# A change to a kernel

A Trainium2 kernel in raw Bass. Each change is traced through the code before it is run; then its result is given, and at the end why.

## The inputs

From the reference program:

~~~python
kernel_name = 'mk_adaln_d1_jaxref_r8_7c14a1'
~~~

The reference program's inputs, by name, type and shape:

~~~text
L0_attn_x: float32 [8, 512, 128]
L0_attn_A: float32 [64, 64]
L0_attn_Bw: float32 [64, 128]
L0_attn_Bb: float32 [64]
L0_attn_Cw: float32 [128, 64]
L0_attn_Cb: float32 [128]
L0_attn_Dw: float32 [128, 128]
L0_attn_Db: float32 [128]
L0_attn_W_ih: float32 [384, 128]
L0_attn_b_ih: float32 [384]
L0_attn_W_hh: float32 [384, 128]
L0_attn_b_hh: float32 [384]
L0_attn_proj_w: float32 [128, 128]
L0_attn_proj_b: float32 [128]
L0_attn_gate_w: float32 [2, 128]
L0_attn_gate_b: float32 [2]
L0_ffn_gate_w: float32 [8, 128]
L0_ffn_w1: float32 [8, 128, 512]
L0_ffn_b1: float32 [8, 512]
L0_ffn_w2: float32 [8, 512, 128]
L0_ffn_b2: float32 [8, 128]
L0_c: float32 [8, 128]
L0_wmod: float32 [128, 768]
~~~

## The kernel

This version passes the check below. Parts that the changes do not touch are left out, as marked.

~~~python
import concourse.bass as bass
from concourse import mybir
from contextlib import ExitStack
F32 = mybir.dt.float32
BF16 = mybir.dt.bfloat16
I32 = mybir.dt.int32
U32 = mybir.dt.uint32
ALU = mybir.AluOpType
ACT = mybir.ActivationFunctionType
AX = mybir.AxisListType
P = 128
B = 8
T = 16
NT = 32
SSM = 64
E = 8
FC = 4
EPS = 1e-5
BANK = 512
R_WIDE, N_WIDE, Z_WIDE, S_WIDE = 16, 32, 32, 128
HW = 32
KB = 3
W_HH, W_IH, W_B, W_DG = 0, 3 * P, 6 * P, 7 * P
W_PROJ = W_DG + P + 2
W_ROUTE = W_PROJ + P
W_MOD = W_ROUTE + E
W_ALL = W_MOD + 6 * P
BI_ALL = 2 * P + 2
CB_N, CB_IH, CB_HH = 0, 2, 5
CB_ALL = 8
C_ID, C_SCORE = 0, P
C_ALL = C_SCORE + E
Y_S, Y_G, Y_R = 0, P, P + 2
SEED_STEPS = 6
BIAS_STEPS = 9
SIZE = [6, 7, 7, 6, 5]
NG = len(SIZE)
FIRST = [sum(SIZE[:k]) for k in range(NG)]
GMAX = max(SIZE)
SMAX = GMAX + E - 1
SLOT0 = [sum(SIZE[:k]) + k * (E - 1) for k in range(NG + 1)]
NSLOT = SLOT0[NG]
ORDER = [("slot", n) for n in range(SLOT0[NG - 1])]
for i in range(SIZE[-1] + E - 1):
    ORDER.append(("slot", SLOT0[NG - 1] + i))
    if i % 4 == 3 and i // 4 < 2:
        ORDER.append(("expert", i // 4))
ORDER += [("expert", e) for e in range(sum(what == "expert" for what, _ in ORDER), E)]
SLOT_OF = {i: n for i, (what, n) in enumerate(ORDER) if what == "slot"}
EXPERT_OF = {i: n for i, (what, n) in enumerate(ORDER) if what == "expert"}
DISPATCH_STEPS = 10
PLACE_STEPS = 5
BLOCKS = -(-(E * GMAX + E - 1) // FC) * FC
NBUF = 7
ND = 4
RING = 12
W_EXP = 2 * FC * P + FC + P
ENDED = (2, 2, 0, 0, 0, 0, 0, 0, 0, 1, 1, 0, 0, 0, 1, 0)
NEXT = (0, 0, 0, 0, 0, 0, 0, 1, 1, 0, 0, 1, 1, 1, 0, 0)
ROOM = 2
def taken(u):
    return (ENDED[u % T] if u >= T else 0) + (NEXT[u % T] if u < (NT - 1) * T else 0)
def group_of_tile(j):
    return max(k for k in range(NG) if FIRST[k] <= j)
def group_of_slot(n):
    return max(k for k in range(NG) if SLOT0[k] <= n)
def last_tile(k):
    return FIRST[k] + SIZE[k] - 1
NS = FIRST[-1] + SIZE[-1]
def place_at(j, n):
    if n < 2:
        return (j + 2) * T - 1
    return (j + 2) * T + (n - 2 if j + 2 < NT else 0)
def dispatch_at(k, n):
    at = (last_tile(k) + 2) * T
    return at + (2 + n if at < NT * T else 1 + n // 3)
def scatter_at(j):
    return (j + 2) * T + (4 if j + 2 < NT else 0)
def rows_at(k):
    return dispatch_at(k, DISPATCH_STEPS - 1) + 1
def schedule():
    at, u, used = {}, 0, 0
    def room(u):
        if u >= NT * T:
            return 3 if u < NT * T + T else 2
        return ROOM - taken(u)
    for k in range(NG):
        first, end = SLOT0[k], SLOT0[k + 1] if k < NG - 1 else len(ORDER)
# ... lines 89 to 100 left out
        for i, what in enumerate(todo):
# ... lines 102 to 108 left out
UNITS = schedule()
Y_STEP = {SLOT_OF[i]: u for u, what in UNITS.items() for kind, i, second in what
          if kind == "B" and second and i in SLOT_OF}
Y_AT = {u: n for n, u in Y_STEP.items()}
def final_steps():
    gather, final, u, f = {}, {}, 0, 0
    for k in range(NG):
        done = Y_STEP[SLOT0[k + 1] - 1]
        for i in range(SIZE[k]):
            u = max(u + 1, done + 4)
            if u < NT * T:
                u += (9 - u) % (T if k < 2 else T // 2)
            if u >= NT * T:
                u = max(u, gather[FIRST[k] + i - 1] + 5 if FIRST[k] + i else 0, NT * T + 9)
            gather[FIRST[k] + i] = u
            f = max(f + 1, u + (6 if u < NT * T else 12))
            final[FIRST[k] + i] = f
    return gather, final
GATHER_AT, FINAL_AT = final_steps()
TAIL = NT * T + 1
U_END = max(max(FINAL_AT.values()), max(UNITS)) + 4
def adaln_kernel(nc, x, silu_in, weights, ssm_weights, w1, b1, w2, b2, col_bias, bias_a, bias_b,
                 bias_const, const, out):
    ctx = ExitStack()
    with ctx:
        def sb(name, shape, dt=F32):
            return ctx.enter_context(nc.sbuf_tensor(name, shape, dt))
        def bank(name):
            return ctx.enter_context(nc.psum_tensor(name, [P, 512], F32))
        def sem(name):
            return ctx.enter_context(nc.semaphore(name))
# ... lines 140 to 202 left out
        order_i = sb("order_i", [P, P], I32)
        before = sb("before", [P, P], BF16)
# ... lines 205 to 207 left out
        block_row = sb("block_row", [P, E, GMAX])
        ones_e = sb("ones_e", [P, E])
        onehot = sb("onehot", [P, NT, E], BF16)
# ... lines 211 to 214 left out
        n_slots = sb("n_slots", [P, E])
        end_slot = sb("end_slot", [P, E])
        pos_f = sb("pos_f", [P, 1])
        pos = sb("pos", [P, NT], U32)
        passed = sb("passed", [P, SMAX, E])
        ended = sb("ended", [P, SMAX, E])
        expert_f = sb("expert_f", [P, SMAX])
        first_f = sb("first_f", [P, SMAX])
        block_f = sb("block_f", [P, SMAX])
        expert = sb("expert", [P, NG, SMAX], I32)
        place = sb("place", [P, NG, SMAX], I32)
        xs_sb = sb("xs_sb", [P, NBUF, P])
        xT = sb("xT", [P, 2, P])
        hid_a = sb("hid_a", [P, 2, P])
        hid_b = sb("hid_b", [P, 2, P])
        y_sb = sb("y_sb", [P, NBUF, P])
        yg = sb("yg", [P, 4, P])
        fin_g = sb("fin_g", [P, P])
        o_sb = sb("o_sb", [P, 2, P])
        gate = sb("gate", [P, E])
        acc = sb("acc", [P, P])
        nr_bank = [bank("nr_bank0"), bank("nr_bank1")]
        z_bank, s_bank = bank("z_bank"), bank("s_bank")
        hid_bank = [bank("hid_bank_a"), bank("hid_bank_b")]
        y_bank = bank("y_bank")
        work = bank("work")
        rows = [nc.dram_tensor(f"rows{g}", (BLOCKS * P, P), F32) for g in range(3)]
        c_loaded, s_loaded, m_loaded = sem("c_loaded"), sem("s_loaded"), sem("m_loaded")
        x0_loaded, w_loaded, x_loaded = sem("x0_loaded"), sem("w_loaded"), sem("x_loaded")
        bias_loaded = sem("bias_loaded")
        bias_step, ones_set, ws_cleared = sem("bias_step"), sem("ones_set"), sem("ws_cleared")
        ct_sig_done, ct_done, ct_ready = sem("ct_sig_done"), sem("ct_done"), sem("ct_ready")
        mod_filled, mod_taken, mod_copied, mod_step, mod_ready = (
            sem("mod_filled"), sem("mod_taken"), sem("mod_copied"), sem("mod_step"), sem("mod_ready"))
        s_ready, bank_filled, w_all_loaded = sem("s_ready"), sem("bank_filled"), sem("w_all_loaded")
        state_zeroed, zeros_set, ring_cleared = sem("state_zeroed"), sem("zeros_set"), sem("ring_cleared")
        h_hist_ready, s_hist_ready = sem("h_hist_ready"), sem("s_hist_ready")
# ... lines 252 to 266 left out
        route_step, prob_done, onehot_ready = sem("route_step"), sem("prob_done"), sem("onehot_ready")
        iota_set, tables_set = sem("iota_set"), sem("tables_set")
        rank_filled, placed, dispatch = sem("rank_filled"), sem("placed"), sem("dispatch")
        rows_zeroed = [sem(f"rows_zeroed{g}") for g in range(3)]
        scattered, xs_loaded = [sem(f"scattered{g}") for g in range(3)], [sem(f"xs_loaded{b}") for b in range(NBUF)]
        wx_loaded = [sem(f"wx_loaded{b}") for b in range(NBUF)]
        y_stored = [sem(f"y_stored{b}") for b in range(NBUF)]
        yg_loaded = [sem(f"yg_loaded{b}") for b in range(4)]
        x_filled, xT_ready = sem("x_filled"), sem("xT_ready")
        w1a_ready, w1b_ready, relu_a_ready, relu_b_ready = (
            sem("w1a_ready"), sem("w1b_ready"), sem("relu_a_ready"), sem("relu_b_ready"))
        gate_ready, acc_step = sem("gate_ready"), sem("acc_step")
        w2_done, y_ready, fin_step, o_ready, stored = (
            sem("w2_done"), sem("y_ready"), sem("fin_step"), sem("o_ready"),
            [sem("stored0"), sem("stored1")])
        def ge(eng, s, n):
            if n > 0:
                eng.wait_ge(s, n)
        def exists(tile):
            return 0 <= tile < NT
        def steps(step):
            for u in range(U_END):
                step(u, u // T, u // T % 2, u % T)
        def below(n, b, m):
            return len(range(b, n, m)) if n > b else 0
        def r_cols(q, t, width=B):
            return nr_bank[1 - q][:, 2 * P + t * B:2 * P + t * B + width]
        def n_pairs(q, t, width=B):
            return nr_bank[q][:, 2 * t * B:2 * (t * B + width)].rearrange("p (b k) -> p b k", k=2)
        def h_of(q, t, width=B):
            return h_ring[:, q, t, 0:3 * width].rearrange("p (b m) -> p b m", m=3)[:, :, 2]
        def scan_data(pq, pt):
            return h_ring[:, pq, pt, 1:1 + 3 * B]
        def blocks(k):
            return rows[k % 3].ap().rearrange("(s p) d -> p s d", p=P)
        def bias1(i, chunk):
            if i in EXPERT_OF:
                return w_all[:, EXPERT_OF[i], 2 * FC * P + chunk:2 * FC * P + chunk + 1]
            return bx1[:, SLOT_OF[i] % NBUF, chunk:chunk + 1]
        def dense_y(e):
            return (nr_bank[0], nr_bank[1], z_bank, s_bank)[e % ND][:, 0:P]
        def z_cols(g, width=B):
            at = g % (2 * T) * B
            return z_bank[:, at:at + width]
        def s_cols(g, rows=P, width=B):
            at = g % (2 * T) * B
            return s_bank[0:rows, at:at + width]
# ... lines 314 to 318 left out
        def _(eng):
# ... lines 320 to 335 left out
            def zero_rows(g):
                eng.dma_start(rows[g].ap().rearrange("(p s r) d -> p s (r d)", p=P, r=FC),
                              zeros[:, :].unsqueeze(1).to_broadcast([P, BLOCKS // FC, BANK])
                              ).then_inc(rows_zeroed[g], 16)
            zero_rows(0)
            block_of = {}
            def load_expert(n):
                k, b = group_of_slot(n), n % NBUF
                s = n - SLOT0[k]
                ge(eng, y_ready, n - NBUF + 1)
                eng.wait_ge(dispatch, DISPATCH_STEPS * (k + 1))
                if n == 0:
                    eng.wait_ge(w_all_loaded, 64)
                e = eng.value_load(expert[0:1, k, s:s + 1], min_val=0, max_val=E - 1)
                eng.dma_start(wx[:, b:b + 1, :], w_all[:, bass.ds(e, 1), :]).then_inc(wx_loaded[b], 16)
                if s == 0:
                    eng.wait_ge(scattered[k % 3], 16 * sum(SIZE[i] for i in range(k % 3, k + 1, 3)))
                at = block_of[n] = eng.value_load(place[0:1, k, s:s + 1], min_val=0, max_val=BLOCKS - 1)
                eng.dma_start(xs_sb[:, b:b + 1, :], blocks(k)[:, bass.ds(at, 1), :]).then_inc(xs_loaded[b], 16)
            def store_y(n):
                k, b = group_of_slot(n), n % NBUF
                ge(eng, y_ready, n + 1)
                at = block_of.pop(n, None)
                eng.dma_start(blocks(k)[:, bass.ds(at, 1), :], y_sb[:, b:b + 1, :]).then_inc(y_stored[b], 16)
            load_at = {}
            for n in range(NSLOT):
                k = group_of_slot(n)
                at = rows_at(k)
                if n >= NBUF:
                    at = max(at, Y_STEP[n - NBUF] + 1)
                load_at.setdefault(at, []).append(n)
            def step(u, c, q, t):
                if t == 0 and c in (2, 6):
                    ge(eng, h_ready, u)
                    zero_rows(1 if c == 2 else 2)
                if u - 1 in Y_AT and u - 1 < TAIL:
                    store_y(Y_AT[u - 1])
                for n in load_at.get(u, []):
                    load_expert(n)
                for j in range(NS):
                    if u == FINAL_AT[j] + 3 and FINAL_AT[j] < TAIL:
                        ge(eng, o_ready, j + 1)
                        eng.dma_start(out[:, j * P:(j + 1) * P], o_sb[:, j % 2, :]).then_inc(stored[j % 2], 16)
            steps(step)
            for q in range(2):
                eng.wait_ge(stored[q], 16 * NT // 2)
        @block.gpsimd
        def _(eng):
# ... lines 384 to 391 left out
            eng.memset(s_ring[:, 0, :, :], 0.0).then_inc(state_zeroed, 1)
            nc.gpsimd.iota(order_i[:, :], [[1, P]], base=0, channel_multiplier=-1).then_inc(iota_set, 1)
            nc.gpsimd.iota(count_i[:, :], [[1, 16]], base=0, channel_multiplier=0).then_inc(iota_set, 1)
            nc.gpsimd.iota(block_i[:, :], [[P, E * GMAX]], base=0, channel_multiplier=0).then_inc(iota_set, 1)
            eng.wait_ge(zeros_set, 3)
            def rstd(j, mv, ve, rs, step, ve_done, ready):
                ge(eng, step, 3 * j + 2)
                ge(eng, ready, j)
                nc.gpsimd.tensor_tensor(ve[:, :], mv[:, 1:2], eps[:, :], ALU.add).then_inc(ve_done, 1)
                ge(eng, ve_done, j + 1)
                nc.gpsimd.tensor_tensor(rs[:, :], ve[:, :], half[:, :], ALU.pow).then_inc(ready, 1)
            def index(tensor, j):
                return bass.IndirectOffsetOnAxis(ap=tensor[:, j:j + 1], axis=0)
            def scatter(j):
                k = group_of_tile(j)
                if j == FIRST[k]:
                    eng.wait_ge(rows_zeroed[k % 3], 16)
                    if k >= 3:
                        for b in range(4):
                            ge(eng, yg_loaded[b], 16 * below(FIRST[k - 2], b, 4))
                eng.wait_ge(placed, PLACE_STEPS * (j + 1))
                nc.gpsimd.indirect_dma_start(rows[k % 3].ap(), index(pos, j),
                                             h2_ring[:, j % RING, :], None).then_inc(scattered[k % 3], 16)
            def gather(j):
                k = group_of_tile(j)
                for b in range(NBUF):
                    ge(eng, y_stored[b], 16 * below(SLOT0[k + 1], b, NBUF))
                ge(eng, o_ready, j - 3)
                nc.gpsimd.indirect_dma_start(yg[:, j % 4, :], None,
                                             rows[k % 3].ap(), index(pos, j)).then_inc(yg_loaded[j % 4], 16)
            rstd(0, mv1, ve1, rs1, ln1_step, ve1_done, rs1_ready)
            def step(u, c, q, t):
                if t == 1 and exists(c + 1):
                    rstd(c + 1, mv1, ve1, rs1, ln1_step, ve1_done, rs1_ready)
                if t == 6 and exists(c - 1):
                    rstd(c - 1, mv2, ve2, rs2, ln2_step, ve2_done, rs2_ready)
                for j in range(NS):
                    if u == scatter_at(j):
                        ge(eng, h_ready, min(u, NT * T))
                        scatter(j)
                    if u == GATHER_AT[j]:
                        ge(eng, h_ready, min(u, NT * T))
                        gather(j)
            steps(step)
        @block.scalar
        def _(eng):
            eng.dma_start(w_sb[:, W_MOD:], weights[:, W_MOD:]).then_inc(m_loaded, 16)
            eng.wait_ge(zeros_set, 1)
            def clear(ring, first, end, width):
                nc.scalar.copy(ring[:, 1, first:end, :], zeros[:, 0:width].unsqueeze(1).to_broadcast(
                    [P, end - first, width])).then_inc(ring_cleared, 1)
            clear(h_ring, 0, 8, 3 * HW)
            eng.wait_ge(c_loaded, 16)
# ... lines 445 to 449 left out
            def pre_transposed(j, q):
                ge(eng, h1T_filled, j + 1)
                nc.scalar.copy(h1T[:, q, :], work[:, 0:P]).then_inc(h1T_ready, 1)
            def seed_r(q):
                nc.scalar.copy(r_cols(q, 0, P), r_seed[:, :]).then_inc(r_seeded, 1)
            def seed_z(q):
                nc.scalar.copy(z_bank[:, q * P:(q + 1) * P], z_seed[:, :]).then_inc(z_seeded, 1)
            def seed_s(q):
                nc.scalar.copy(s_bank[:, q * P:(q + 1) * P], s_seed[:, :]).then_inc(s_seeded, 1)
            def exponentials(j):
                ge(eng, ld_ready, j + 1)
                ge(eng, onehot_ready, j)
                nc.scalar.activation(sp[:, :], ld[:, :], ACT.Sigmoid).then_inc(sp_ready, 1)
                nc.scalar.activation(sn[:, :], ld[:, :], ACT.Sigmoid, scale=-1.0).then_inc(sp_ready, 1)
            def seed_n_part(q, part):
                half = slice(part * P, (part + 1) * P)
                nc.scalar.copy(nr_bank[q][:, half], n_seed[:, half]).then_inc(n_seeded, 1)
            def leave_psum(kind, i):
                if kind == "X":
                    n = SLOT_OF[i]
                    ge(eng, x_filled, n + 1)
                    nc.scalar.copy(xT[:, n % 2, :], hid_bank[0][:, P:2 * P]).then_inc(xT_ready, 1)
                else:
                    h = kind == "C"
                    ge(eng, w1a_ready, 2 * i + h + 1)
                    nc.scalar.activation(hid_a[:, h, :], hid_bank[0][:, 0:P], ACT.Relu,
                                         bias=bias1(i, 2 * h)).then_inc(relu_a_ready, 1)
            def step(g, c, q, t):
# ... lines 478 to 531 left out
                                             scale=g_sb[:, 1:2]).then_inc(yr_ready, 1)
                    if t == 9:
                        ge(eng, h2T_filled, j + 1)
                        nc.scalar.copy(h2T[:, 1 - q, :], work[:, 0:P]).then_inc(h2T_ready, 1)
                if exists(c + 1) and t == 7:
                    pre_transposed(c + 1, 1 - q)
                for kind, n, second in UNITS.get(g, [])[0:1]:
                    if not second and kind in "XAC":
                        leave_psum(kind, n)
                if g - 1 in Y_AT and g - 1 >= TAIL:
                    n = Y_AT[g - 1]
                    k = group_of_slot(n)
                    s = n - SLOT0[k]
                    ge(eng, y_ready, n + 1)
                    ge(eng, dispatch, DISPATCH_STEPS * (k + 1))
                    at = eng.value_load(place[0:1, k, s:s + 1], min_val=0, max_val=BLOCKS - 1)
                    eng.dma_start(blocks(k)[:, bass.ds(at, 1), :], y_sb[:, n % NBUF:n % NBUF + 1, :]
                                  ).then_inc(y_stored[n % NBUF], 16)
                for j in range(NS):
                    if g == FINAL_AT[j] + 3 and FINAL_AT[j] >= TAIL:
                        store_out(j)
            def store_out(j):
                ge(eng, o_ready, j + 1)
                eng.dma_start(out[:, j * P:(j + 1) * P], o_sb[:, j % 2, :]).then_inc(stored[j % 2], 16)
            eng.wait_ge(seed_step, SEED_STEPS)
            ge(eng, mod_copied, 1)
            seed_r(0)
# ... lines 559 to 569 left out
        def _(eng):
            nc.vector.memset(h_ring[:, 1, T - 1, :], 0.0).then_inc(state_zeroed, 1)
            nc.vector.memset(h_ring[:, 0, :, :], 0.0).then_inc(state_zeroed, 1)
            eng.wait_ge(ct_sig_done, 1)
            nc.vector.tensor_tensor(ct_sig[:, :], ct_sig[:, :], ct_sb[:, :], ALU.mult).then_inc(ct_done, 1)
            eng.wait_ge(ct_done, 1)
            nc.vector.tensor_copy(ct_tok[:, :].rearrange("p (t b) -> p t b", b=B),
                                  ct_sig[:, :].unsqueeze(1).to_broadcast([P, T, B])).then_inc(ct_ready, 1)
            def layer_norm(j, st, mv, rs, xc, scale, shift, out, step, rs_ready, ready, part):
                xs = x_sb[:, j * P:(j + 1) * P]
                if part == 0:
# ... lines 581 to 584 left out
                if part == 2:
                    ge(eng, step, 3 * j + 2)
                    nc.vector.scalar_tensor_tensor(out=xc[:, :], in0=xs, scalar=mv[:, 0:1], in1=scale,
                                                   op0=ALU.subtract, op1=ALU.mult).then_inc(step, 1)
                if part == 3:
                    ge(eng, step, 3 * j + 3)
                    ge(eng, rs_ready, j + 1)
                    nc.vector.scalar_tensor_tensor(out=out, in0=xc[:, :], scalar=rs[:, 0:1], in1=shift,
                                                   op0=ALU.mult, op1=ALU.add).then_inc(ready, 1)
            def pre(j, part):
                if part == 3:
                    ge(eng, h1T_filled, j)
                layer_norm(j, st1, mv1, rs1, xc1, mod_ca, mod_sa, h1[:, :], ln1_step, rs1_ready, h1_ready, part)
            def post(j, part):
                if part == 3 and j >= RING:
                    k = group_of_tile(j - RING)
                    ge(eng, scattered[k % 3], 16 * sum(SIZE[i] for i in range(k % 3, k + 1, 3)))
                layer_norm(j, st2, mv2, rs2, xc2, mod_cb, mod_sb, h2_ring[:, j % RING, :], ln2_step, rs2_ready, h2_ready,
                           part)
# ... lines 604 to 641 left out
            nc.vector.memset(ones_bf[:, :], 1.0).then_inc(ones_set, 1)
            nc.vector.memset(ones_e[:, :], 1.0).then_inc(tables_set, 1)
            eng.wait_ge(state_zeroed, 7)
            def bias_part(n):
                if n == 0:
                    eng.wait_ge(bias_loaded, 48)
                    nc.vector.tensor_tensor(part_f[:, :], ba_sb[:, :], bb_sb[:, :], ALU.add).then_inc(bias_step, 1)
                    return
                eng.wait_ge(bias_step, n)
# ... lines 651 to 654 left out
                if what == 1 and k == 0:
                    nc.vector.tensor_scalar(bias_bf[:, :], part_b[:, :], mask, None, ALU.mult).then_inc(bias_step, 1)
                if what == 1 and k > 0:
                    nc.vector.scalar_tensor_tensor(out=bias_bf[:, :], in0=part_b[:, :], scalar=mask,
                                                   in1=bias_bf[:, :], op0=ALU.mult, op1=ALU.add).then_inc(bias_step, 1)
                if what == 2:
                    nc.vector.tensor_tensor(part_f[:, :], part_f[:, :], part_b[:, :],
                                            ALU.subtract).then_inc(bias_step, 1)
            def route(j, jq, t):
                if t == 10:
                    ge(eng, logits_filled, j + 1)
                    nc.vector.reduce_max(lmax[:, :], work[:, 0:E], AX.X).then_inc(lmax_done, 1)
                if t == 11:
                    ge(eng, lmax_done, j + 1)
                    nc.vector.tensor_scalar(ld[:, :], work[:, 0:E], lmax[:, 0:1], None,
                                            ALU.subtract).then_inc(ld_ready, 1)
                    ge(eng, ld_ready, j + 1)
                    nc.vector.scalar_tensor_tensor(out=score[:, :], in0=ld[:, :], scalar=0.0,
                                                   in1=const_sb[:, C_SCORE:C_SCORE + E],
                                                   op0=ALU.is_ge, op1=ALU.mult).then_inc(route_step, 1)
                if t == 12:
                    ge(eng, route_step, 5 * j + 1)
                    nc.vector.reduce_max(top[:, :], score[:, :], AX.X).then_inc(route_step, 1)
                    ge(eng, sp_ready, 2 * j + 2)
                    nc.vector.reciprocal(rn[:, :], sn[:, :]).then_inc(route_step, 1)
                    ge(eng, route_step, 5 * j + 3)
                    nc.vector.tensor_tensor(ex[:, :], sp[:, :], rn[:, :], ALU.mult).then_inc(route_step, 1)
                if t == 13:
                    ge(eng, route_step, 5 * j + 4)
                    nc.vector.reduce_sum(esum[:, :], ex[:, :], AX.X).then_inc(route_step, 1)
                    ge(eng, route_step, 5 * j + 5)
                    nc.vector.reciprocal(prob[:, j:j + 1], esum[:, :]).then_inc(prob_done, 1)
                    nc.vector.tensor_scalar(onehot[:, j, :], score[:, :], top[:, 0:1], None,
                                            ALU.is_equal).then_inc(onehot_ready, 1)
            def tables(n):
                if n == 0:
                    eng.wait_ge(iota_set, 3)
                    nc.vector.tensor_scalar(before[:, :], order_i[:, :], 0.0, None, ALU.is_gt).then_inc(tables_set, 1)
                if n == 1:
                    nc.vector.tensor_copy(count[:, :], count_i[:, :]).then_inc(tables_set, 1)
                    nc.vector.tensor_copy(block_row[:, :, :].rearrange("p e i -> p (e i)"),
                                          block_i[:, :]).then_inc(tables_set, 1)
                if n == 2:
                    eng.wait_ge(tables_set, 4)
            def place_rows(j, n):
                done = PLACE_STEPS * j
                before_j = block_row[:, :, 0] if j in FIRST else next_row[:, j - 1, :]
                if n == 0:
                    ge(eng, rank_filled, j + 1)
                    ge(eng, placed, done)
                    nc.vector.tensor_tensor(row[:, :], before_j, work[:, 0:E], ALU.add).then_inc(placed, 1)
                if n == 1:
                    nc.vector.tensor_tensor(next_row[:, j, :], before_j, work[:, P:P + E], ALU.add).then_inc(placed, 1)
                if n == 2:
                    ge(eng, placed, done + 2)
                    nc.vector.tensor_tensor(row_own[:, :], row[:, :], onehot[:, j, :], ALU.mult).then_inc(placed, 1)
                if n == 3:
                    ge(eng, placed, done + 3)
                    nc.vector.reduce_sum(pos_f[:, :], row_own[:, :], AX.X).then_inc(placed, 1)
                if n == 4:
                    ge(eng, placed, done + 4)
                    nc.vector.tensor_copy(pos[:, j:j + 1], pos_f[:, :]).then_inc(placed, 1)
            def lay_out(k, n):
                m, s = SIZE[k], SIZE[k] + E - 1
                ge(eng, placed, PLACE_STEPS * (last_tile(k) + 1))
                ge(eng, dispatch, DISPATCH_STEPS * k + n)
                if n == 0:
                    nc.vector.tensor_tensor(over[:, :, 0:m],
                                            next_row[:, last_tile(k), :].unsqueeze(2).to_broadcast([P, E, m]),
                                            block_row[:, :, 0:m], ALU.is_gt).then_inc(dispatch, 1)
                if n == 1:
                    nc.vector.reduce_sum(n_slots[:, :], over[:, :, 0:m], AX.X).then_inc(dispatch, 1)
                if n == 2:
                    nc.vector.tensor_tensor_scan(end_slot[:, :], ones_e[:, :], n_slots[:, :], 0.0,
                                                 ALU.mult, ALU.add).then_inc(dispatch, 1)
                ends = end_slot[:, :].unsqueeze(1).to_broadcast([P, s, E])
                if n == 3:
                    nc.vector.tensor_tensor(passed[:, 0:s, :], ends, count[:, 0:s].unsqueeze(2).to_broadcast([P, s, E]),
                                            ALU.is_le).then_inc(dispatch, 1)
                if n == 4:
                    nc.vector.reduce_sum(expert_f[:, 0:s], passed[:, 0:s, :], AX.X).then_inc(dispatch, 1)
                if n == 5:
                    nc.vector.tensor_tensor(ended[:, 0:s, :], passed[:, 0:s, :], ends, ALU.mult).then_inc(dispatch, 1)
                if n == 6:
                    nc.vector.reduce_max(first_f[:, 0:s], ended[:, 0:s, :], AX.X).then_inc(dispatch, 1)
                if n == 7:
                    nc.vector.scalar_tensor_tensor(out=block_f[:, 0:s], in0=expert_f[:, 0:s], scalar=float(GMAX),
                                                   in1=first_f[:, 0:s], op0=ALU.mult,
                                                   op1=ALU.subtract).then_inc(dispatch, 1)
                if n == 8:
                    nc.vector.tensor_tensor(place[:, k, 0:s], block_f[:, 0:s], count[:, 0:s],
                                            ALU.add).then_inc(dispatch, 1)
                if n == 9:
                    nc.vector.tensor_scalar(expert[:, k, 0:s], expert_f[:, 0:s], float(E - 1), None,
                                            ALU.min).then_inc(dispatch, 1)
            def step(g, c, q, t):
                if g == 0:
                    eng.wait_ge(mod_ready, 1)
                if g == T:
                    eng.wait_ge(x_loaded, 16)
                    eng.wait_ge(ring_cleared, 7)
                pq, pt = (q, t - 1) if t else (1 - q, T - 1)
                k = t % 2
                if exists(c):
                    ge(eng, rn_ready, 2 * g + 2)
                    pairs = nr_bank[q][:, 2 * t * B:2 * (t + 1) * B]
                    nc.vector.tensor_tensor_scan(pairs, r_fac[:, k, :, :].rearrange("p b k -> p (b k)"), pairs,
                                                 0.0, ALU.mult, ALU.add).then_inc(pre_n_ready, 1)
                if 0 < g <= NT * T:
                    ge(eng, s_fac_ready, g)
                    nc.vector.tensor_tensor(s_ring[0:SSM, pq, pt, 0:B], s_cols(g - 1, SSM), s_fac[0:SSM, :],
                                            ALU.mult).then_inc(hs_ready, 1)
                if exists(c):
                    ge(eng, tanh_ready, g + 1)
                    nc.vector.tensor_tensor_scan(h_ring[:, q, t, 0:3 * B],
                                                 z_fac[:, k, :, :].rearrange("p b m -> p (b m)"),
                                                 scan_data(pq, pt), 0.0, ALU.mult, ALU.add).then_inc(h_ready, 1)
                j = c - 1
                if exists(j):
                    xs = x_sb[:, j * P:(j + 1) * P]
                    if t == 3:
                        ge(eng, yr_ready, j + 1)
                        nc.vector.scalar_tensor_tensor(out=mix[:, :], in0=work[:, Y_S:Y_S + P],
                                                       scalar=g_sb[:, 0:1], in1=yr_sb[:, :],
                                                       op0=ALU.mult, op1=ALU.add).then_inc(mix_ready, 1)
                    if t == 4:
                        ge(eng, mix_ready, j + 1)
                        nc.vector.tensor_tensor(mixg[:, :], mix[:, :], mod_ga, ALU.mult).then_inc(mixg_done, 1)
                    if t == 5:
                        ge(eng, mixg_done, j + 1)
                        nc.vector.tensor_tensor(xs, mixg[:, :], xs, ALU.add).then_inc(x1_ready, 1)
                        ge(eng, x1_ready, j + 1)
                        post(j, 0)
                    if t in (6, 7, 8):
                        post(j, t - 5)
                    if 10 <= t <= 13:
                        route(j, 1 - q, t)
                if c == NT and t == 13:
                    ge(eng, prob_done, NT)
                    ge(eng, onehot_ready, NT)
                    nc.vector.tensor_scalar(gate[:, :], onehot[:, NT - 1, :], prob[:, NT - 1:NT], None,
                                            ALU.mult).then_inc(gate_ready, 1)
                if c == NT + 1 and t < E:
                    b2_e = w_all[:, t, 2 * FC * P + FC:W_EXP]
                    ge(eng, gate_ready, 1)
                    ge(eng, acc_step, t)
                    if t == 0:
                        nc.vector.tensor_scalar(acc[:, :], b2_e, gate[:, 0:1], None, ALU.mult).then_inc(acc_step, 1)
                    else:
                        nc.vector.scalar_tensor_tensor(out=acc[:, :], in0=b2_e, scalar=gate[:, t:t + 1],
                                                       in1=acc[:, :], op0=ALU.mult, op1=ALU.add).then_inc(acc_step, 1)
                if c == 0 and t < BIAS_STEPS:
                    bias_part(t)
# ... lines 808 to 820 left out
                for kind, i, second in UNITS.get(g, []):
                    if second and kind in "AC":
                        h = kind == "C"
                        ge(eng, w1b_ready, 2 * i + h + 1)
                        nc.vector.tensor_scalar(hid_b[:, h, :], hid_bank[1][:, 0:P], bias1(i, 2 * h + 1), 0.0,
                                                ALU.add, ALU.max).then_inc(relu_b_ready, 1)
                    if second and kind == "B" and i in EXPERT_OF:
                        e = EXPERT_OF[i]
                        ge(eng, w2_done, 2 * i + 2)
                        ge(eng, acc_step, E + e)
                        nc.vector.scalar_tensor_tensor(out=acc[:, :], in0=dense_y(e), scalar=gate[:, e:e + 1],
                                                       in1=acc[:, :], op0=ALU.mult, op1=ALU.add).then_inc(acc_step, 1)
                    if second and kind == "B" and i in SLOT_OF:
                        n = SLOT_OF[i]
                        ge(eng, w2_done, 2 * i + 2)
                        ge(eng, y_stored[n % NBUF], 16 * (n // NBUF))
                        nc.vector.tensor_tensor(y_sb[:, n % NBUF, :], y_bank[:, 0:P], bx2[:, n % NBUF, :],
                                                ALU.add).then_inc(y_ready, 1)
                for j in range(NS):
                    if g == FINAL_AT[j]:
                        eng.wait_ge(yg_loaded[j % 4], 16 * (j // 4 + 1))
                        ge(eng, o_ready, j)
                        nc.vector.scalar_tensor_tensor(out=fin_g[:, :], in0=yg[:, j % 4, :], scalar=prob[:, j:j + 1],
                                                       in1=mod_gb, op0=ALU.mult, op1=ALU.mult).then_inc(fin_step, 1)
                        ge(eng, fin_step, j + 1)
                        ge(eng, stored[j % 2], 16 * (j // 2))
                        nc.vector.tensor_tensor(o_sb[:, j % 2, :], fin_g[:, :], x_sb[:, j * P:(j + 1) * P],
                                                ALU.add).then_inc(o_ready, 1)
            steps(step)
            j = NT - 1
# ... lines 851 to 858 left out
        def _(eng):
            mm = nc.tensor.matmul
            def fill(filled):
                mm(filled[:, :], zeros[:, 0:P], zeros[:, :], start=True, stop=True).then_inc(bank_filled, 1)
# ... lines 863 to 899 left out
            def state_space(g, pq, pt):
                return mm(s_cols(g, width=S_WIDE), ws_sb[:, 0:P], s_ring[:, pq, pt, :],
                          start=False, stop=True, skip_group_check=True)
            def count_of(kinds, u, place):
                return sum(kind in kinds and second
                           for at, what in UNITS.items() if at <= u
                           for i, (kind, n, second) in enumerate(what) if at < u or i < place)
            def hold_clock(u, place, width):
                ge(eng, relu_b_ready, count_of("AC", u, place))
                mm(hid_bank[1][:, 0:width], ident, w_sb[:, W_MOD:W_MOD + width], start=True, stop=True)
            def unit(kind, i, second):
                h = kind in "CB"
                at = (2 * h + second) * P
                dense = i in EXPERT_OF
                e, n = EXPERT_OF.get(i), SLOT_OF.get(i)
                b = None if dense else n % NBUF
                if kind == "X":
                    eng.wait_ge(xs_loaded[b], 16 * (n // NBUF + 1))
                    ge(eng, relu_a_ready, 2 * i)
                    nc.tensor.transpose(hid_bank[0][:, P:2 * P], xs_sb[:, b, :], ident).then_inc(x_filled, 1)
                    return
                if kind in "AC":
                    if kind == "A" and not second:
                        if dense:
                            ge(eng, h2T_ready, NT)
                        else:
                            eng.wait_ge(wx_loaded[b], 16 * (n // NBUF + 1))
                            ge(eng, xT_ready, n + 1)
                    ge(eng, (relu_a_ready, relu_b_ready)[second], 2 * i + h)
                    mm(hid_bank[second][:, 0:P], w_all[:, e, at:at + P] if dense else wx1[:, b, at:at + P],
                       h2T[:, (NT - 1) % 2, :] if dense else xT[:, n % 2, :],
                       start=True, stop=True).then_inc((w1a_ready, w1b_ready)[second], 1)
                    return
                if kind == "D" and not second:
# ... lines 934 to 946 left out
            def repeated(columns):
                return columns.unsqueeze(1).to_broadcast([P, P // E, E])
            def tile_work(c, q, t, g):
                j = c - 1
                if exists(j):
# ... lines 952 to 968 left out
                            ge(eng, h1T_ready, c + 2)
                        nc.tensor.transpose(work[:, 0:P], h2_ring[:, j % RING, :], ident).then_inc(h2T_filled, 1)
                    if t == 10:
                        ge(eng, h2T_ready, j + 1)
                        mm(work[:, 0:P], h2T[:, jq, :], repeated(w_sb[:, W_ROUTE:W_ROUTE + E]),
                           start=True, stop=True).then_inc(logits_filled, 1)
                    if t == 14:
                        ge(eng, onehot_ready, c)
                        if c == 1:
                            eng.wait_ge(tables_set, 4)
                        mm(work[:, 0:P], before[:, :], repeated(onehot[:, j, :]),
                           start=True, stop=True, skip_group_check=True)
                        mm(work[:, P:2 * P], ones_bf[:, :], repeated(onehot[:, j, :]),
                           start=False, stop=True, skip_group_check=True).then_inc(rank_filled, 1)
                if exists(c + 1):
                    if t == 7:
                        ge(eng, mix_ready, c)
                        pre(c + 1, 1 - q, 0)
                    if t == 8:
                        ge(eng, rn_ready, 2 * g + 2)
                        pre(c + 1, 1 - q, 1)
            def step(g, c, q, t):
                if g == T:
                    eng.wait_ge(bias_step, BIAS_STEPS)
                    eng.wait_ge(ones_set, 1)
                    eng.wait_ge(ring_cleared, 7)
                pq, pt = (q, t - 1) if t else (1 - q, T - 1)
                if exists(c):
                    ge(eng, h_ready, g)
                    if t in (2, 3) and exists(c + 1):
                        ge(eng, n_seeded, 2 * c + 1 + t)
                    h = h_of(pq, pt, HW)
                    mm(r_cols(q, t, R_WIDE), w_sb[:, W_HH:W_HH + P], h[:, 0:R_WIDE],
                       start=False, stop=True, skip_group_check=True).then_inc(r_ready, 1)
                    if t == 4 and exists(c + 1):
                        ge(eng, r_seeded, c + 2)
                    mm(n_pairs(q, t, N_WIDE)[:, :, 0], w_sb[:, W_HH + 2 * P:W_HH + 3 * P], h[:, 0:N_WIDE],
                       start=False, stop=True, skip_group_check=True).then_inc(rn_ready, 1)
                    if t == 6 and exists(c + 1):
                        ge(eng, z_seeded, c + 2)
                    z = z_cols(g, Z_WIDE)
                    mm(z, w_sb[:, W_HH + P:W_HH + 2 * P], h[:, 0:z.shape[1]],
                       start=False, stop=True, skip_group_check=True).then_inc(z_ready, 1)
                tile_work(c, q, t, g)
                units = UNITS.get(g, [])
                for kind, n, second in units:
                    unit(kind, n, second)
                if exists(c):
                    room = ROOM - taken(g) - len(units)
                    if room == 2:
                        hold_clock(g, len(units), 2 * P)
                    if room == 1:
                        hold_clock(g, len(units), P)
                    if t == 5 and exists(c + 1):
                        ge(eng, s_seeded, c + 2)
                    ge(eng, hs_ready, g)
                    if t == 13 and exists(c + 1):
                        pre(c + 1, 1 - q, 4)
                    state_space(g, pq, pt).then_inc(s_ready, 1)
                if exists(c + 1):
                    if t == 11:
                        ge(eng, tanh_ready, g + 1)
                        pre(c + 1, 1 - q, 2)
                    if t == 12:
                        ge(eng, sig_ready, g + 1)
                        pre(c + 1, 1 - q, 3)
            steps(step)
def kernel(**inputs):
# ... lines 1037 to 1041 left out
    def zeros(*shape):
        return np.zeros(shape, f32)
# ... lines 1044 to 1056 left out
    def rows(*parts):
        return np.tile(np.concatenate(parts), (KB, 1))
# ... lines 1059 to 1064 left out
    arrays = dict(x=x, silu_in=a["c"].T, weights=weights, ssm_weights=ssm_weights, w1=w1, b1=b1, w2=w2, b2=np.tile(a["ffn_b2"].reshape(-1), (P, 1)),
# ... lines 1066 to 1068 left out
    for name, array in arrays.items():
        array = np.ascontiguousarray(array)
        feeds[f"in_{name}"] = array
        args.append(nc.dram_tensor(f"in_{name}", array.shape, mybir.dt.from_np(array.dtype),
                                   kind="ExternalInput").ap())
    args.append(nc.dram_tensor("out_0", (P, NT * P), F32, kind="ExternalOutput").ap())
# ... lines 1075 to 1079 left out
~~~

## The check

Each version is built for the chip and then run in the instruction-level simulator with its race detector on. The run must end, and the outputs must be finite and agree with the reference within bounds. A version can fail by a data race, a semaphore race, a deadlock, NaN or inf, wrong values, a read of memory that it has not written, or a refusal by the build. The simulator fills memory that was never written with NaN and refuses most reads of bytes that still belong to an earlier tile.

## Change 1, to the kernel above

~~~diff
--- before.py
+++ after.py
@@ -50,6 +50,7 @@
 EXPERT_OF = {i: n for i, (what, n) in enumerate(ORDER) if what == "expert"}
 DISPATCH_STEPS = 10
 PLACE_STEPS = 5
+INDEX_STEPS = 6
 BLOCKS = -(-(E * GMAX + E - 1) // FC) * FC
 NBUF = 7
 ND = 4
@@ -119,13 +120,14 @@
             if u < NT * T:
                 u += (9 - u) % (T if k < 2 else T // 2)
             if u >= NT * T:
-                u = max(u, gather[FIRST[k] + i - 1] + 5 if FIRST[k] + i else 0, NT * T + 9)
+                u = max(u, gather[FIRST[k] + i - 1] + (9 if k < NG - 1 else 3), NT * T + 13)
             gather[FIRST[k] + i] = u
             f = max(f + 1, u + (6 if u < NT * T else 12))
             final[FIRST[k] + i] = f
     return gather, final
 GATHER_AT, FINAL_AT = final_steps()
 TAIL = NT * T + 1
+X_STEP = {SLOT_OF[i]: u for u, what in UNITS.items() for kind, i, second in what if kind == "X"}
 U_END = max(max(FINAL_AT.values()), max(UNITS)) + 4
 def adaln_kernel(nc, x, silu_in, weights, ssm_weights, w1, b1, w2, b2, col_bias, bias_a, bias_b,
                  bias_const, const, out):
@@ -223,6 +225,13 @@
         block_f = sb("block_f", [P, SMAX])
         expert = sb("expert", [P, NG, SMAX], I32)
         place = sb("place", [P, NG, SMAX], I32)
+        index_f = sb("index_f", [P, 1])
+        x_index = sb("x_index", [P, SMAX], U32)
+        before_slot = sb("before_slot", [P, E])
+        shift = sb("shift", [P, E])
+        own_shift = sb("own_shift", [P, SIZE[-1], E])
+        tile_shift = sb("tile_shift", [P, SIZE[-1]])
+        y_index = sb("y_index", [P, SIZE[-1]], U32)
         xs_sb = sb("xs_sb", [P, NBUF, P])
         xT = sb("xT", [P, 2, P])
         hid_a = sb("hid_a", [P, 2, P])
@@ -239,6 +248,7 @@
         y_bank = bank("y_bank")
         work = bank("work")
         rows = [nc.dram_tensor(f"rows{g}", (BLOCKS * P, P), F32) for g in range(3)]
+        y_rows = nc.dram_tensor("y_rows", ((SIZE[-1] + E - 1) * P, P), F32)
         c_loaded, s_loaded, m_loaded = sem("c_loaded"), sem("s_loaded"), sem("m_loaded")
         x0_loaded, w_loaded, x_loaded = sem("x0_loaded"), sem("w_loaded"), sem("x_loaded")
         bias_loaded = sem("bias_loaded")
@@ -273,6 +283,8 @@
         y_stored = [sem(f"y_stored{b}") for b in range(NBUF)]
         yg_loaded = [sem(f"yg_loaded{b}") for b in range(4)]
         x_filled, xT_ready = sem("x_filled"), sem("xT_ready")
+        index_step = sem("index_step")
+        last_loaded = [sem(f"last_loaded{b}") for b in range(NBUF)]
         w1a_ready, w1b_ready, relu_a_ready, relu_b_ready = (
             sem("w1a_ready"), sem("w1b_ready"), sem("relu_a_ready"), sem("relu_b_ready"))
         gate_ready, acc_step = sem("gate_ready"), sem("acc_step")
@@ -348,6 +360,8 @@
                     eng.wait_ge(w_all_loaded, 64)
                 e = eng.value_load(expert[0:1, k, s:s + 1], min_val=0, max_val=E - 1)
                 eng.dma_start(wx[:, b:b + 1, :], w_all[:, bass.ds(e, 1), :]).then_inc(wx_loaded[b], 16)
+                if k == NG - 1:
+                    return
                 if s == 0:
                     eng.wait_ge(scattered[k % 3], 16 * sum(SIZE[i] for i in range(k % 3, k + 1, 3)))
                 at = block_of[n] = eng.value_load(place[0:1, k, s:s + 1], min_val=0, max_val=BLOCKS - 1)
@@ -355,7 +369,11 @@
             def store_y(n):
                 k, b = group_of_slot(n), n % NBUF
                 ge(eng, y_ready, n + 1)
-                at = block_of.pop(n, None)
+                if k == NG - 1:
+                    s = n - SLOT0[k]
+                    eng.dma_start(y_rows.ap()[s * P:(s + 1) * P, :], y_sb[:, b, :]).then_inc(y_stored[b], 16)
+                    return
+                at = block_of.pop(n)
                 eng.dma_start(blocks(k)[:, bass.ds(at, 1), :], y_sb[:, b:b + 1, :]).then_inc(y_stored[b], 16)
             load_at = {}
             for n in range(NSLOT):
@@ -368,7 +386,7 @@
                 if t == 0 and c in (2, 6):
                     ge(eng, h_ready, u)
                     zero_rows(1 if c == 2 else 2)
-                if u - 1 in Y_AT and u - 1 < TAIL:
+                if u - 1 in Y_AT:
                     store_y(Y_AT[u - 1])
                 for n in load_at.get(u, []):
                     load_expert(n)
@@ -417,14 +435,30 @@
                 for b in range(NBUF):
                     ge(eng, y_stored[b], 16 * below(SLOT0[k + 1], b, NBUF))
                 ge(eng, o_ready, j - 3)
+                if k == NG - 1:
+                    nc.gpsimd.indirect_dma_start(yg[:, j % 4, :], None, y_rows.ap(),
+                                                 index(y_index, j - FIRST[k])).then_inc(yg_loaded[j % 4], 16)
+                    return
                 nc.gpsimd.indirect_dma_start(yg[:, j % 4, :], None,
                                              rows[k % 3].ap(), index(pos, j)).then_inc(yg_loaded[j % 4], 16)
+            def load_rows(n):
+                k, b = NG - 1, n % NBUF
+                s = n - SLOT0[k]
+                ge(eng, x_filled, n - NBUF + 1)
+                if s == 0:
+                    eng.wait_ge(index_step, INDEX_STEPS)
+                    eng.wait_ge(scattered[k % 3], 16 * sum(SIZE[i] for i in range(k % 3, k + 1, 3)))
+                nc.gpsimd.indirect_dma_start(xs_sb[:, b, :], None, rows[k % 3].ap(),
+                                             index(x_index, s)).then_inc(last_loaded[b], 16)
             rstd(0, mv1, ve1, rs1, ln1_step, ve1_done, rs1_ready)
             def step(u, c, q, t):
                 if t == 1 and exists(c + 1):
                     rstd(c + 1, mv1, ve1, rs1, ln1_step, ve1_done, rs1_ready)
                 if t == 6 and exists(c - 1):
                     rstd(c - 1, mv2, ve2, rs2, ln2_step, ve2_done, rs2_ready)
+                for n in range(SLOT0[NG - 1], NSLOT):
+                    if u == max(rows_at(NG - 1) + 1, X_STEP[n] - 12):
+                        load_rows(n)
                 for j in range(NS):
                     if u == scatter_at(j):
                         ge(eng, h_ready, min(u, NT * T))
@@ -538,15 +572,6 @@
                 for kind, n, second in UNITS.get(g, [])[0:1]:
                     if not second and kind in "XAC":
                         leave_psum(kind, n)
-                if g - 1 in Y_AT and g - 1 >= TAIL:
-                    n = Y_AT[g - 1]
-                    k = group_of_slot(n)
-                    s = n - SLOT0[k]
-                    ge(eng, y_ready, n + 1)
-                    ge(eng, dispatch, DISPATCH_STEPS * (k + 1))
-                    at = eng.value_load(place[0:1, k, s:s + 1], min_val=0, max_val=BLOCKS - 1)
-                    eng.dma_start(blocks(k)[:, bass.ds(at, 1), :], y_sb[:, n % NBUF:n % NBUF + 1, :]
-                                  ).then_inc(y_stored[n % NBUF], 16)
                 for j in range(NS):
                     if g == FINAL_AT[j] + 3 and FINAL_AT[j] >= TAIL:
                         store_out(j)
@@ -695,7 +720,8 @@
                     nc.vector.tensor_copy(block_row[:, :, :].rearrange("p e i -> p (e i)"),
                                           block_i[:, :]).then_inc(tables_set, 1)
                 if n == 2:
-                    eng.wait_ge(tables_set, 4)
+                    nc.vector.tensor_copy(index_f[:, :], order_i[:, 0:1]).then_inc(tables_set, 1)
+                    eng.wait_ge(tables_set, 5)
             def place_rows(j, n):
                 done = PLACE_STEPS * j
                 before_j = block_row[:, :, 0] if j in FIRST else next_row[:, j - 1, :]
@@ -747,6 +773,32 @@
                 if n == 9:
                     nc.vector.tensor_scalar(expert[:, k, 0:s], expert_f[:, 0:s], float(E - 1), None,
                                             ALU.min).then_inc(dispatch, 1)
+            def indices(n):
+                k, m, s = NG - 1, SIZE[-1], SIZE[-1] + E - 1
+                if n == 0:
+                    ge(eng, dispatch, DISPATCH_STEPS * NG)
+                    nc.vector.tensor_scalar(x_index[:, 0:s], place[:, k, 0:s], float(P), index_f[:, 0:1],
+                                            ALU.mult, ALU.subtract).then_inc(index_step, 1)
+                if n == 1:
+                    nc.vector.tensor_tensor(before_slot[:, :], end_slot[:, :], n_slots[:, :],
+                                            ALU.subtract).then_inc(index_step, 1)
+                if n == 2:
+                    ge(eng, index_step, 2)
+                    nc.vector.scalar_tensor_tensor(out=shift[:, :], in0=before_slot[:, :], scalar=float(P),
+                                                   in1=block_row[:, :, 0], op0=ALU.mult,
+                                                   op1=ALU.subtract).then_inc(index_step, 1)
+                if n == 3:
+                    ge(eng, index_step, 3)
+                    nc.vector.tensor_tensor(own_shift[:, :, :], onehot[:, FIRST[k]:FIRST[k] + m, :],
+                                            shift[:, :].unsqueeze(1).to_broadcast([P, m, E]),
+                                            ALU.mult).then_inc(index_step, 1)
+                if n == 4:
+                    ge(eng, index_step, 4)
+                    nc.vector.reduce_sum(tile_shift[:, :], own_shift[:, :, :], AX.X).then_inc(index_step, 1)
+                if n == 5:
+                    ge(eng, index_step, 5)
+                    nc.vector.tensor_tensor(y_index[:, :], pos[:, FIRST[k]:FIRST[k] + m], tile_shift[:, :],
+                                            ALU.add).then_inc(index_step, 1)
             def step(g, c, q, t):
                 if g == 0:
                     eng.wait_ge(mod_ready, 1)
@@ -789,6 +841,8 @@
                         post(j, t - 5)
                     if 10 <= t <= 13:
                         route(j, 1 - q, t)
+                if c == NT and 5 <= t < 5 + INDEX_STEPS:
+                    indices(t - 5)
                 if c == NT and t == 13:
                     ge(eng, prob_done, NT)
                     ge(eng, onehot_ready, NT)
@@ -914,7 +968,11 @@
                 e, n = EXPERT_OF.get(i), SLOT_OF.get(i)
                 b = None if dense else n % NBUF
                 if kind == "X":
-                    eng.wait_ge(xs_loaded[b], 16 * (n // NBUF + 1))
+                    first = SLOT0[NG - 1]
+                    if n < first:
+                        eng.wait_ge(xs_loaded[b], 16 * (n // NBUF + 1))
+                    else:
+                        eng.wait_ge(last_loaded[b], 16 * ((n - first) // NBUF + 1))
                     ge(eng, relu_a_ready, 2 * i)
                     nc.tensor.transpose(hid_bank[0][:, P:2 * P], xs_sb[:, b, :], ident).then_inc(x_filled, 1)
                     return
@@ -975,7 +1033,7 @@
                     if t == 14:
                         ge(eng, onehot_ready, c)
                         if c == 1:
-                            eng.wait_ge(tables_set, 4)
+                            eng.wait_ge(tables_set, 5)
                         mm(work[:, 0:P], before[:, :], repeated(onehot[:, j, :]),
                            start=True, stop=True, skip_group_check=True)
                         mm(work[:, P:2 * P], ones_bf[:, :], repeated(onehot[:, j, :]),
~~~

### Trace

1. The diff, hunk by hunk.
   - Constant `INDEX_STEPS = 6`.
   - `final_steps`: tail gathers are spaced 9 or 3 steps, with floor 525 (was 5 and 521).
   - `X_STEP` is derived from `UNITS`.
   - SBUF tiles `index_f`, `x_index`, `before_slot`, `shift`, `own_shift`, `tile_shift`, `y_index`; DRAM `y_rows`.
   - Semaphores `index_step` and `last_loaded[0..6]`.
   - SP: for the last group `load_expert` loads only `wx`; `store_y` writes `y_rows`, now also in the tail.
   - GpSimd: `gather` uses `y_rows`/`y_index` for the last group; new `load_rows`.
   - ACT: the tail y store is removed.
   - DVE: `index_f` copy, `tables_set` 5, new `indices(0..5)`.
   - PE: X waits on `last_loaded`; `tables_set` 5.

2. Constants. FIRST = 0, 6, 13, 20, 26; SLOT0 = 0, 13, 27, 41, 54, 66. The last group is k=4, slots 54..65 (12), tiles 26..30, rows[1]. `dispatch_at(4, n)` = 512 + 1 + n//3, so lay_out runs at 513..516 and `rows_at(4)` = 517. `indices` runs at c=32, t=5..10, i.e. 517..522.

3. Does `x_index` equal the old block address? `order_i` is iota [[1, P]] with channel_multiplier -1, so column 0 holds -p. `place*128 - (-p)` = place*128 + p, which is row p of block `place` in `"(s p) d -> p s d"`. An unused slot has expert_f = 8, so place = 56 - first + s. With first at least 5 and s at most 11 that is at most 62, below BLOCKS = 64. In bounds and exact in fp32.

4. Does `y_index` point at the stored row? For a token of expert e, pos = e*896 + rank, because `block_row[:, e, 0]` = 7*128*e. `before_slot` = end - n_slots, the expert's first slot. `shift` = before_slot*128 - e*896. The one-hot sum picks that shift, giving before_slot*128 + rank. `store_y` puts slot s at rows s*128 onward, partition p at s*128 + p. Block i of an expert is slot before_slot + i, the same relation lay_out uses in `place`. Five tiles over eight experts fill at most 5 + 7 = 12 slots, the size of `y_rows`.

5. Are the `indices` operands ordered and legal? The Trainium skill's VectorE page warns that consecutive DVE ops do not make a read after write safe.
   - n=0 waits `dispatch` 50, covering place, end_slot and n_slots.
   - n=1 reads end_slot and n_slots under that same wait.
   - n=2 waits index_step 2, n=3 waits 3, n=4 waits 4, n=5 waits 5.
   - pos is covered by `placed` 155 in lay_out. onehot of tile 30 is covered because PE's rank matmul waited on `onehot_ready` and place_rows waited on `rank_filled`.
   - Operands are SBUF tiles starting at partition 0. The [P,1] scalar `index_f` is fp32 beside an immediate. `index_f` is followed by the wait for `tables_set` 5: ones_e, before, count, block_row, index_f give exactly five.

6. The first loads. `load_rows(54)` at u=518 or later waits x_filled 48, index_step 6, and scattered[1] >= 16*(7+5) = 192. Tile 30 is scattered on this same queue at 512, before the wait. Slot 54 uses b=5; x_filled 48 means slots 0..47 are transposed, and 47 is the previous owner of b=5. Its DMA had landed, since PE waited on `xs_loaded`. Slot 60 uses b=4 with x_filled 54 (owner 53). Slot 61 reuses b=5 and waits x_filled 55, after PE took last_loaded[5] at 16; PE then waits 32. Slot 65, b=2, also waits 32. Two loads of one semaphore are never in flight together.

7. Does blocking GpSimd at 518 starve DVE? DVE needs rstd(31) for `post(31, 3)` at 520. In GpSimd's step, `if t == 6 and exists(c - 1)` precedes the `load_rows` loop, so rs2 is issued first. rstd for c+1 no longer exists at c=32. That direction closes.

8. Does PE meet X(54) too early? `indices(5)` at DVE step 522 follows `route(31, ..., 10)`, which waits logits_filled 32 from PE's tile_work at 522. PE's tile_work precedes its units, so X(54) at 522 or later is safe. An X at 517..521 would form a cycle: PE on last_loaded, GpSimd on index_step, DVE on logits. X_STEP[54] comes from `schedule`, whose placement lines are left out.
   Printed evidence gives a partial bound. Expert 0 sits after four slots of this group. Its second B waits acc_step 8, and acc_step reaches 8 only at DVE step 33*16+7 = 535. PE issues at most three units a step in the tail, and a slot has about nine, so four slots and most of an expert take about fifteen steps. A dense-packed schedule would therefore start near 520 or 521, and any gap moves it earlier. The bound does not settle it.

9. Later loads against gathers. A load at X_STEP[n]-12 waits for slot n-7, an earlier X. A tail final waits for its gather at G, at FINAL = G+12. A load at or before G needs X of slot n-7, at a step before X_STEP[n]. That is at most G+12 both when the load sits at X_STEP[n]-12 and when it sits at 518 (X_STEP[n] at most 530). PE gets there without DVE passing that final.

10. Gather buffers. In the last group gather(j) waits o_ready j-3, i.e. FINAL of j-4. With spacing 3 that is G-12+12 = G, a DVE step that needs no later gather. `y_index` is read only after `load_rows(54)` took index_step 6 on the same sequencer. The lookup `gather[FIRST[k]+i-1]` is evaluated only when u >= 512, so tile 0 does not reach key -1 on an early schedule.

11. Stores. The removed ACT block took its `y_ready` and `dispatch` waits with it; SP keeps `ge(eng, y_ready, n + 1)` and needs no `place` for the last group now. SP stores at Y_STEP+1, so each slot is stored once. `y_stored[b]` for a later slot cannot rise before the earlier store ended, because DVE waits `16 * (n // NBUF)` before writing y_sb. The gather waits `below(66, b, 7)` stores on all seven semaphores, so every row of `y_rows` is written before it is read. rows[1] is no longer written after its scatters.

12. Output ring. With final spacing 3, DVE at F waits on the store of tile j-2, issued by ACT at F-6+3 = F-3. That closes. Added SBUF is 324 bytes per partition before padding; eight semaphores are added.

13. Weighing. Addresses, buffer reuse and counts close. The riskiest new access is the indirect load into `xs_sb`, closed by `ge(eng, x_filled, n - NBUF + 1)` and the `last_loaded` wait. The open item is the unprinted X_STEP[54]; below 522 it would hang. The forecast is a pass, with deadlock as the main alternative.

Verdict before the run: it passes the check (chance of passing: 76 in 100).

### Result

The version passed the check. It also gave the right result on a Trainium2 chip.

## Why change 1 passed

A near version deadlocked:

~~~text
DeadlockException: Deadlock detected!
simulate(): machine quiescent with 17 timeline(s) still parked — deadlock:
  Core 0: DVE waits for an instruction of its own.
  Core 0: DVE is stuck at I-13706 (TensorScalarPtr, kernel.py:779): dispatch (Sem169) is 49 and must be >= 50. DVE I-13709 (TensorScalarPtr, kernel.py:773) would add 1, but comes 2 instructions after this
~~~

From that version to this one:

~~~diff
--- before.py
+++ after.py
@@ -249,5 +249,5 @@
         work = bank("work")
         rows = [nc.dram_tensor(f"rows{g}", (BLOCKS * P, P), F32) for g in range(3)]
-        y_rows = nc.dram_tensor("y_rows", (SMAX * P, P), F32)
+        y_rows = nc.dram_tensor("y_rows", ((SIZE[-1] + E - 1) * P, P), F32)
         c_loaded, s_loaded, m_loaded = sem("c_loaded"), sem("s_loaded"), sem("m_loaded")
         x0_loaded, w_loaded, x_loaded = sem("x0_loaded"), sem("w_loaded"), sem("x_loaded")
@@ -285,4 +285,5 @@
         x_filled, xT_ready = sem("x_filled"), sem("xT_ready")
         index_step = sem("index_step")
+        last_loaded = [sem(f"last_loaded{b}") for b in range(NBUF)]
         w1a_ready, w1b_ready, relu_a_ready, relu_b_ready = (
             sem("w1a_ready"), sem("w1b_ready"), sem("relu_a_ready"), sem("relu_b_ready"))
@@ -449,5 +450,5 @@
                     eng.wait_ge(scattered[k % 3], 16 * sum(SIZE[i] for i in range(k % 3, k + 1, 3)))
                 nc.gpsimd.indirect_dma_start(xs_sb[:, b, :], None, rows[k % 3].ap(),
-                                             index(x_index, s)).then_inc(xs_loaded[b], 16)
+                                             index(x_index, s)).then_inc(last_loaded[b], 16)
             rstd(0, mv1, ve1, rs1, ln1_step, ve1_done, rs1_ready)
             def step(u, c, q, t):
@@ -841,6 +842,6 @@
                     if 10 <= t <= 13:
                         route(j, 1 - q, t)
-                if c == NT and 4 <= t < 4 + INDEX_STEPS:
-                    indices(t - 4)
+                if c == NT and 5 <= t < 5 + INDEX_STEPS:
+                    indices(t - 5)
                 if c == NT and t == 13:
                     ge(eng, prob_done, NT)
@@ -968,5 +969,9 @@
                 b = None if dense else n % NBUF
                 if kind == "X":
-                    eng.wait_ge(xs_loaded[b], 16 * (n // NBUF + 1))
+                    first = SLOT0[NG - 1]
+                    if n < first:
+                        eng.wait_ge(xs_loaded[b], 16 * (n // NBUF + 1))
+                    else:
+                        eng.wait_ge(last_loaded[b], 16 * ((n - first) // NBUF + 1))
                     ge(eng, relu_a_ready, 2 * i)
                     nc.tensor.transpose(hid_bank[0][:, P:2 * P], xs_sb[:, b, :], ident).then_inc(x_filled, 1)
~~~

A tight place is DVE waiting on its own queue. `indices(0)` runs `ge(eng, dispatch, DISPATCH_STEPS * NG)`, which needs 50. The last increment comes from `lay_out(4, 9)`. `dispatch_at(4, 9)` is 512 + 1 + 3 = 516, so DVE issues it in step 516. This version calls `indices(t - 5)` under `5 <= t < 5 + INDEX_STEPS`, so `indices(0)` falls in step 517, behind that increment. The margin is one step.

The near version used `4 <= t < 4 + INDEX_STEPS`, which puts `indices(0)` in step 516 too. The message shows the order inside that step: DVE is stuck at I-13706 with `dispatch` at 49, and I-13709, which would add 1, comes later on the same engine. Both are TensorScalarPtr, matching the `x_index` and `expert` instructions. The call to `lay_out` is in left-out lines; the message supplies its position.

The rule is that an in-order queue cannot pass a wait whose increment sits behind it. It comes from the message, and from the Trainium skill's description of the VectorE queue as strict FIFO.

The near diff also moved the last group's row loads from `xs_loaded` to `last_loaded` and trimmed `y_rows` from 14 to 12 blocks. No run isolates those edits (not run).

The trace in hindsight. The forecast was right. Step 2 held the deciding numbers, `lay_out` at 513..516 and `indices` at 517..522, but neither it nor step 5 asked whether the increment to 50 precedes the wait on DVE's own queue. Step 13 named another access as riskiest.

Step 8 is false at "take about fifteen steps": `room` gives 3 only before 528 and 2 after. By its own nine units a slot, 44 units ending at 535 put 16 in 528..535 and 28 in ten steps before, about eighteen in all, a start near 518.

Step 8 also rests on the left-out part of `schedule`. The pass settles its doubt: slot 54's X does not fall in 517..521. The counts in steps 3 to 7 and 9 to 12 recompute.

To carry over. When a new stage on an in-order engine waits for a count that the same engine raises, compare the step of the last increment with the step of the wait, and if they are equal, the call order within the step.
